# A change to a kernel

A Trainium2 kernel in raw Bass. Each change is traced through the code before it is run; then its result is given, and at the end why.

## The inputs

From the reference program:

~~~python
kernel_name = 'mk_xattn_seq_d4_seqx_r4_5dce55'
~~~

The reference program's inputs, by name, type and shape:

~~~text
x: float32 [2, 1024, 288]
ctx_1152: float32 [2, 154, 288]
mask_BxSxS2_ff0: float32 [2, 1024, 154]
L0_xattn_ln1_g: float32 [288]
L0_xattn_ln1_b: float32 [288]
L0_xattn_wq1: float32 [288, 288]
L0_xattn_bq1: float32 [288]
L0_xattn_wk1: float32 [288, 288]
L0_xattn_bk1: float32 [288]
L0_xattn_wv1: float32 [288, 288]
L0_xattn_bv1: float32 [288]
L0_xattn_wo1: float32 [288, 288]
L0_xattn_bo1: float32 [288]
L0_xattn_ln2_g: float32 [288]
L0_xattn_ln2_b: float32 [288]
L0_xattn_wq2: float32 [288, 288]
L0_xattn_bq2: float32 [288]
L0_xattn_wk2: float32 [288, 288]
L0_xattn_bk2: float32 [288]
L0_xattn_wv2: float32 [288, 288]
L0_xattn_bv2: float32 [288]
L0_xattn_wo2: float32 [288, 288]
L0_xattn_bo2: float32 [288]
L0_xattn_ln3_g: float32 [288]
L0_xattn_ln3_b: float32 [288]
L0_xattn_wfc1: float32 [1152, 288]
L0_xattn_bfc1: float32 [1152]
L0_xattn_wfc2: float32 [288, 1152]
L0_xattn_bfc2: float32 [288]
L1_xattn_ln1_g: float32 [288]
L1_xattn_ln1_b: float32 [288]
L1_xattn_wq1: float32 [288, 288]
L1_xattn_bq1: float32 [288]
L1_xattn_wk1: float32 [288, 288]
L1_xattn_bk1: float32 [288]
L1_xattn_wv1: float32 [288, 288]
L1_xattn_bv1: float32 [288]
L1_xattn_wo1: float32 [288, 288]
L1_xattn_bo1: float32 [288]
L1_xattn_ln2_g: float32 [288]
L1_xattn_ln2_b: float32 [288]
L1_xattn_wq2: float32 [288, 288]
L1_xattn_bq2: float32 [288]
L1_xattn_wk2: float32 [288, 288]
L1_xattn_bk2: float32 [288]
L1_xattn_wv2: float32 [288, 288]
L1_xattn_bv2: float32 [288]
L1_xattn_wo2: float32 [288, 288]
L1_xattn_bo2: float32 [288]
L1_xattn_ln3_g: float32 [288]
L1_xattn_ln3_b: float32 [288]
L1_xattn_wfc1: float32 [1152, 288]
L1_xattn_bfc1: float32 [1152]
L1_xattn_wfc2: float32 [288, 1152]
L1_xattn_bfc2: float32 [288]
L2_xattn_Wq: float32 [288, 288]
L2_xattn_Wk: float32 [288, 288]
L2_xattn_Wv: float32 [288, 288]
L2_xattn_Wo: float32 [288, 288]
L2_xattn_Wk_vip: float32 [288, 288]
L2_xattn_Wv_vip: float32 [288, 288]
L2_xattn_Wo_vip: float32 [288, 288]
L3_xattn_Wq: float32 [288, 288]
L3_xattn_Wk: float32 [288, 288]
L3_xattn_Wv: float32 [288, 288]
L3_xattn_Wo: float32 [288, 288]
L3_xattn_Wk_vip: float32 [288, 288]
L3_xattn_Wv_vip: float32 [288, 288]
L3_xattn_Wo_vip: float32 [288, 288]
~~~

## The kernel

This version passes the check below. Parts that the changes do not touch are left out, as marked.

~~~python
from contextlib import ExitStack
import concourse.bass as bass
from concourse import mybir
F32 = mybir.dt.float32
BF16 = mybir.dt.bfloat16
ALU = mybir.AluOpType
ACT = mybir.ActivationFunctionType
AX = mybir.AxisListType
P = 128
B, S, C = 2, 1024, 288
H, D = 16, 18
FF = 1152
S2 = 154
NVIP = 68
NT = S // P
KC = 96
CT = C // KC
FT = FF // KC
ZR = 9
KZ = KC + ZR
ZQ = 6
KQ = KC + ZQ
QKV = 3 * C
R1 = (QKV + 3 * C + FF) // KC
R2 = C // KC
O_WO, O_Q2, O_O2, O_F1, O_F2 = QKV, QKV + C, QKV + 2 * C, QKV + 3 * C, QKV + 3 * C + FF
OALL = O_F2 + C
MR = 4
SK = MR + 6 * D
VW = 32
MAGIC = 12582912.0
QSCALE = float(D) ** -0.5
def dims(ap, pattern, **sizes):
    return ap.rearrange(pattern, **sizes)
# ... lines 35 to 54 left out
class Stage:
    def __init__(self, name, sem):
        self.acc_ready = sem(f"{name}_acc_ready")
        self.acc_free = sem(f"{name}_acc_free")
        self.x_ready = sem(f"{name}_x_ready")
        self.hi_ready = sem(f"{name}_hi_ready")
        self.r_ready = sem(f"{name}_r_ready")
# ... lines 62 to 67 left out
        self.v_done = sem(f"{name}_v_done")
        self.in_ready = sem(f"{name}_in_ready")
        self.inT_ready = sem(f"{name}_inT_ready")
        self.inT_done = sem(f"{name}_inT_done")
def xattn_stack(nc, x, ctxT, mask, maskT, wrows, wfc2, bias, lng, lnb, wkvT, bkv, w23T, out, scratch):
    with ExitStack() as ctx:
        def sb(name, shape, dt=F32):
            return ctx.enter_context(nc.sbuf_tensor(name, shape, dt))
        def sem(name):
            return ctx.enter_context(nc.semaphore(name))
        xs = sb("xs", [P, B, NT, C])
        weights = sb("weights", [P, (CT * O_F2 + FT * C) // 2])
        w1T = dims(weights[:, 0:CT * O_F2 // 2].bitcast(BF16), "p (c o) -> p c o", c=CT)
# ... lines 81 to 123 left out
        RW = R1 + R2
# ... lines 125 to 134 left out
        MK = S2 // 2
# ... lines 136 to 148 left out
        FQ = (FF + ZR + 1) // 2
        ffq = [arena[:, o + j * FQ:o + (j + 1) * FQ].bitcast(BF16) for j in range(2)]
        o += 2 * FQ
        FP = FT * P // 2
        ffT = [dims(arena[:, o + j * FP:o + (j + 1) * FP].bitcast(BF16), "p (c n) -> p c n", c=FT) for j in range(2)]
        fin = [work[:, j * 2 * C:(j + 1) * 2 * C] for j in range(2)]
        finT = [work[0:KC, 4 * C + j * 6 * P:4 * C + (j + 1) * 6 * P] for j in range(2)]
        ps = ctx.enter_context(nc.psum_tensor("ps", [P, 8, 512], F32))
        def bank(n, parts=P):
            return ps[0:parts, n, :]
        def bank_bf(n, parts=P):
            return ps[0:parts, n, :].bitcast(BF16)
        def heads_of(ap, copies):
            return dims(ap, "p (h d) -> p h d", h=H).unsqueeze(2).to_broadcast([ap.shape[0], H, copies, D])
        def stack_q(j, slot, copies):
            v = stk[:, j % 3, 0, :, MR + slot * D:MR + (slot + copies) * D]
            return dims(v, "p h (r d) -> p h r d", r=copies)
        def stack_k(j, slot, copies, parts=P):
            v = stk[0:parts, j % 3, 1, :, MR:SK]
            v = dims(v, "p h (r d) -> p h r d", r=6)
            return v[:, :, slot:slot + 2 * copies - 1:2, :]
        def stack_psum(first, width=P):
            v = dims(ps[0:SK, first:first + 2, :].bitcast(BF16), "p a (h n) -> p (a h) n", h=H // 2)
            return v[:, :, 0:width]
# ... lines 173 to 211 left out
        kv = {k: {n: sem(f"{k}_{n}") for n in ("kv_begin", "kv_mm", "kv_stk", "kv_tr", "kv_done")}
              for k in ("cross", "vip")}
        st_qkv, st_q2, st_q3 = Stage("qkv", sem), Stage("q2", sem), Stage("q3", sem)
        st_out = Stage("out", sem)
        at_self = Attention("self", sem, [(t * P, P) for t in range(NT)], S, 1, 2)
# ... lines 217 to 220 left out
        def stand(engine, semaphore, value):
            engine.wait_ge(semaphore, value)
            engine.sem_inc(passed[engine.engine.name], 1)
        @block.sync
        def _(sp):
            for b in range(B):
                sp.dma_start(xs[:, b], x[b].rearrange("(t p) c -> p t c", p=P)).then_inc(x_loaded, 16)
            with sp.Fori(0, 2) as l:
                sp.wait_ge(prep_begin, l + 1)
# ... lines 230 to 254 left out
            for b in range(B):
                sp.dma_start(out[b].rearrange("(t p) c -> p t c", p=P), xs[:, b]).then_inc(stored, 16)
            sp.wait_ge(stored, 16 * B)
        @block.gpsimd
        def _(pool):
# ... lines 260 to 269 left out
            def rstd_of(m):
                pool.wait_ge(var_ready, m + 1)
                pool.tensor_tensor(rstd[:, :], vpe[:, :], mhalf[:, :], ALU.pow).then_inc(rstd_ready, 1)
            def add_bias(b, it, c, i, o0):
                stand(pool, scale_ready, it * 5 + c + 1)
                pool.tensor_tensor(xs[:, b], xs[:, b],
                                   bias_row[:, o0:o0 + C].unsqueeze(1).to_broadcast([P, NT, C]),
                                   ALU.add).then_inc(xb_done, 1)
            def head_values(at, src, it):
                def one(h, j, n, first):
                    stand(pool, at.ot_ready, n + 1 if first else n)
                    pool.tensor_copy(vhead[:, j, 0:src.shape[1], 0:D + 1], src[:, :, h, :]).then_inc(at.vh_ready, 1)
                one(0, 0, it * H, True)
                one(1, 1, it * H + 1, False)
                with pool.Fori(1, H // 2) as u_pair:
                    u = pool.snap(u_pair * 2)
                    for j in range(2):
                        one(u + j, j, pool.snap(it * H + u + j), False)
            with pool.Fori(0, 2) as l:
                with pool.Fori(0, B) as b:
# ... lines 290 to 293 left out
                    for t in range(NT):
                        pool.wait_ge(st_qkv.x_ready, g0 + t + 1)
                        pool.tensor_tensor(values[:, t, :, 0:D],
                                           dims(prod[:, t % 2, 2 * C:QKV], "p (h d) -> p h d", h=H),
                                           dims(bias_row[:, 2 * C:QKV], "p (h d) -> p h d", h=H),
                                           ALU.add).then_inc(st_qkv.v_done, 1)
                    pool.drain()
                    head_values(at_self, values, it)
# ... lines 302 to 313 left out
        def _(act):
            act.sem_inc(at_self.exp_done, 2)
            act.sem_inc(at_cross.exp_done, 2)
            act.sem_inc(at_vip.exp_done, 2)
            act.sem_inc(st_qkv.tk_free, 1)
            act.sem_inc(ft_free, 1)
            for s in (at_self, at_cross, at_vip):
                act.sem_inc(s.ot_ready, 1)
            act.wait_ge(consts_ready, 1)
            def scale_rows(n, src):
                act.wait_ge(scale_ready, n + 1)
                for t in range(NT):
                    act.activation(hbuf[:, t], src[:, t], ACT.Identity, bias=magic[:, 0:1],
                                   scale=rs[:, t:t + 1]).then_inc(y_ready, 1)
            def split_hi(st, j, g, keys):
                act.wait_ge(st.x_ready, g + 1)
                if not keys and j >= 3:
                    act.wait_ge(st.tq_ready, g - 2)
                ins = act.activation(stack_q(j, 0, 3), heads_of(prod[:, j % 2, 0:C], 3), ACT.Copy)
                if keys:
                    ins = act.activation(stack_k(j, 1, 3), heads_of(prod[:, j % 2, C:2 * C], 3), ACT.Copy)
                ins.then_inc(st.hi_ready, 1)
            def split_mid(st, j, g, keys):
                act.wait_ge(st.r_ready, g + 1)
                ins = act.activation(stack_q(j, 3, 2), heads_of(prod[:, j % 2, 0:C], 2), ACT.Copy)
                if keys:
                    ins = act.activation(stack_k(j, 2, 2), heads_of(prod[:, j % 2, C:2 * C], 2), ACT.Copy)
                ins.then_inc(st.mid_ready, 1)
            def attend(at, it):
                KT = at.KT
                def exp(n, j, kt):
                    k0, kn = at.key_tiles[kt]
                    slot = (j * KT + kt) % 4
                    act.wait_ge(at.scores_ready, n * KT + kt + 1)
                    act.wait_ge(at.pv_done, n * KT + kt + 1)
                    act.activation(probs[0:kn, slot, :], dims(ps[0:kn, 2 * (kt % 2):2 * (kt % 2) + 2, :], "p a n -> p (a n)"),
                                   ACT.Exp).then_inc(at.exp_done, 1)
                def copy_rows(h, n):
                    act.wait_ge(at.rows_ready, n + 1)
                    act.activation(qstk[0:at.rows, h, :], bank_bf(7, at.rows), ACT.Copy).then_inc(at.rows_done, 1)
                def copy_out(n):
                    w = 256 * at.groups
                    act.wait_ge(at.pv_done, n * KT + KT + 4)
                    act.activation(oT[:, 0:w], ps[:, 6, 0:w], ACT.Copy).then_inc(at.ot_ready, 1)
                def unit(h, n, j, more, before):
                    exp(n, j, 0)
                    if before:
                        copy_out(n - 1)
                    if more:
                        copy_rows(h + 1, n + 1)
                    for kt in range(1, KT):
                        exp(n, j, kt)
                copy_rows(0, it * H)
                unit(0, it * H, 0, True, False)
                unit(1, it * H + 1, 1, True, True)
                with act.Fori(1, H // 2 - 1) as u_pair:
                    u = act.snap(u_pair * 2)
                    for j in range(2):
                        unit(u + j, act.snap(it * H + u + j), j, True, True)
                unit(H - 2, it * H + H - 2, 0, True, True)
                unit(H - 1, it * H + H - 1, 1, False, True)
                copy_out(it * H + H - 1)
            with act.Fori(0, 2) as l:
                act.wait_ge(wscale_ready, l + 1)
                with act.Fori(0, R1 // 6) as r_six:
                    r = act.snap(r_six * 6)
                    for k in range(6):
                        act.activation(wst1[:, r + k], wst1[:, r + k], ACT.Identity, bias=magic[0:KC, 0:1],
                                       scale=wstat[0:KC, 3, bass.ds(r + k, 1)]).then_inc(wy_ready, 1)
                for r in range(R2):
                    act.activation(wst2[:, r], wst2[:, r], ACT.Identity, bias=magic[0:KC, 0:1],
                                   scale=wstat[0:KC, 3, R1 + r:R1 + r + 1]).then_inc(wy_ready, 1)
                with act.Fori(0, B) as b:
                    it = act.snap(l * B + b)
                    scale_rows(it * 5, hbuf)
                    g0 = act.snap(it * NT)
                    for step in range(NT + 3):
                        if 0 <= step - 1 < NT:
                            split_mid(st_qkv, step - 1, g0 + step - 1, True)
                        if step >= 3:
                            t = step - 3
                            act.wait_ge(st_qkv.tk_ready, g0 + t + 1)
                            act.activation(kstk[0:SK, :, t * P:(t + 1) * P], stack_psum(6), ACT.Copy)\
                                .then_inc(st_qkv.tk_free, 1)
                        if step < NT:
                            split_hi(st_qkv, step, g0 + step, True)
                    attend(at_self, it)
                    scale_rows(it * 5 + 1, attn)
                    scale_rows(it * 5 + 2, hbuf)
                    for step in range(NT + 1):
                        if step:
                            split_mid(st_q2, step - 1, g0 + step - 1, False)
                        if step < NT:
                            split_hi(st_q2, step, g0 + step, False)
                    attend(at_cross, it)
                    scale_rows(it * 5 + 3, attn)
                    scale_rows(it * 5 + 4, hbuf)
                    with act.Fori(0, NT // 2) as t_pair:
                        t = act.snap(t_pair * 2)
                        g = [act.snap(it * NT + t + j) for j in range(2)]
                        for j in range(2):
                            act.wait_ge(f_in, g[j] + 1)
                            act.activation(ff[j], ff[j], ACT.Gelu).then_inc(f_out, 1)
                        for j in range(2):
                            act.wait_ge(f_scale, g[j] + 1)
                            act.activation(ff[j], ff[j], ACT.Identity, bias=magic[:, 0:1],
                                           scale=rs2[:, j:j + 1]).then_inc(f_y, 1)
                        for j in range(2):
                            act.wait_ge(ft_ready, g[j] + 1)
                            act.activation(dims(ffT[j][0:KZ], "p c n -> p (c n)"),
                                           dims(ps[0:KZ, 6:8, :].bitcast(BF16), "p a n -> p (a n)")[:, 0:FT * P],
                                           ACT.Copy).then_inc(ft_free, 1)
            with act.Fori(0, 2) as l:
                with act.Fori(0, B) as b:
                    it = act.snap(l * B + b)
                    act.wait_ge(ctx_begin, it + 1)
                    g0 = act.snap(it * NT)
                    for step in range(NT + 2):
                        if step < NT:
                            if step >= 2:
                                act.wait_ge(st_q3.inT_ready, g0 + step - 1)
                            act.activation(fin[step % 2][:, 0:C], xs[:, b, step], ACT.Copy).then_inc(st_q3.in_ready, 1)
                        if step >= 2:
                            split_mid(st_q3, step - 2, g0 + step - 2, False)
                        if 1 <= step <= NT:
                            split_hi(st_q3, step - 1, g0 + step - 1, False)
                    attend(at_vip, it)
                    act.wait_ge(at_vip.a_done, it * H + H + 2)
                    with act.Fori(0, NT // 2) as t_pair:
                        t = act.snap(t_pair * 2)
                        g = [act.snap(it * NT + t + j) for j in range(2)]
                        for j in range(2):
                            act.wait_ge(st_out.inT_ready, g[j] + 1)
                            act.activation(fin[j][:, 0:C], attn[:, t + j], ACT.Copy)
                            act.activation(fin[j][:, C:2 * C], attn_vip[:, t + j], ACT.Copy)\
                                .then_inc(st_out.in_ready, 1)
        @block.tensor
        def _(pe):
            pe.wait_ge(ident_ready, 2)
            pe.wait_ge(consts_ready, 1)
            def transpose_q8(n):
                for t in range(NT):
                    pe.wait_ge(q8_tile, n * NT + t + 1)
                    for c in range(CT - 1):
                        k = 2 * (t % 4) + c
                        ins = pe.transpose(bank_bf(t // 4, KC)[:, k * P:(k + 1) * P],
                                           q8[:, t, c * KC:(c + 1) * KC], ident[:, :])
                    if t % 4 == 3:
                        ins.then_inc(q8t_psum, 1)
                pe.wait_ge(q8_ready, n + 1)
                for t in range(NT):
                    ins = pe.transpose(bank_bf(2, KQ)[:, t * P:(t + 1) * P], q8[:, t, (CT - 1) * KC:], ident[:, :])
                ins.then_inc(q8t_psum, 1)
            def linear(t, dst, o0, width):
                for c in range(CT):
                    k = KQ if c == CT - 1 else KC
                    ins = pe.matmul(dst, q8T[0:k, c, t, :], w1T[0:k, c, o0:o0 + width],
                                    start=(c == 0), stop=(c == CT - 1))
                return ins
            def transpose_stack(st, j, g, which, first, ready, free):
                pe.wait_ge(free, g + 1)
                for h in range(H):
                    ins = pe.transpose(stack_psum(first)[:, h], stk[:, j % 3, which, h, :], ident[:, :])
                ins.then_inc(ready, 1)
            def project_out(n, o0, idx):
                with pe.Fori(0, NT // 2) as t_pair:
                    t = pe.snap(t_pair * 2)
                    for j in range(2):
                        g = pe.snap(idx * NT + t + j)
                        pe.wait_ge(q8t_ready, n * 3 + 3)
                        pe.wait_ge(lin_free, g + 1)
                        linear(t + j, ps[:, 2 * j, 0:C], o0, C).then_inc(lin_ready, 1)
            def keys_values(kind, it, loaded, need, weights_of):
                s = kv[kind]
                at = at_cross if kind == "cross" else at_vip
                pe.wait_ge(loaded, need)
                pe.wait_ge(s["kv_begin"], it + 1)
                for kt, (k0, kn) in enumerate(at.key_tiles):
                    for which in range(2):
                        for c in range(CT):
                            ins = pe.matmul(ps[0:kn, 2 * kt + which, 0:C], ctxT_sb[:, c, k0:k0 + kn],
                                            weights_of(kt, which, c), start=(c == 0), stop=(c == CT - 1))
                    ins.then_inc(s["kv_mm"], 1)
                for kt, (k0, kn) in enumerate(at.key_tiles):
                    pe.wait_ge(s["kv_stk"], it * 2 + kt + 1)
                    for h in range(H):
                        ins = pe.transpose(stack_psum(4 + 2 * kt, kn)[:, h], stk[0:kn, kt, 1, h, :], ident[0:kn, 0:kn])
                    ins.then_inc(s["kv_tr"], 1)
            def attend(at, it, kk):
                KT, NP1 = at.KT, at.steps
                per = NP1 // KT
                def pass1(h, n, i):
                    pe.wait_ge(at.pass1_free, n * NP1 + i + 1)
                    if at.key_len == S:
                        t, half = i // 2, i % 2
                        ins = pe.matmul(bank(4 + i % 2), qstk[0:SK, h, t * P:(t + 1) * P],
                                        kk[0:SK, h, half * 512:(half + 1) * 512], start=True, stop=True)
                    else:
                        for k in range(2):
                            t = 2 * i + k
                            ins = pe.matmul(ps[:, 4 + i % 2, 256 * k:256 * k + S2], qstk[0:SK, h, t * P:(t + 1) * P],
                                            kk[0:SK, h, 0:S2], start=True, stop=True)
                    ins.then_inc(at.pass1_ready, 1)
                def rows(n, j):
                    pe.wait_ge(at.parts_ready, n + 1)
                    for t in range(NT):
                        ins = pe.transpose(bank_bf(7, at.rows)[:, t * P:(t + 1) * P],
                                           mparts[:, j, t, 0:at.rows], ident[:, :])
                    ins.then_inc(at.rows_ready, 1)
                def scores(h, n, kt):
                    k0, kn = at.key_tiles[kt]
                    pe.wait_ge(at.exp_done, n * KT + kt + 1)
                    for half in range(2):
                        dst = ps[0:kn, 2 * (kt % 2) + half, :]
                        masked_too = at is at_cross
                        ins = pe.matmul(dst, kk[0:SK, h, k0:k0 + kn], qstk[0:SK, h, half * 512:(half + 1) * 512],
                                        start=True, stop=not masked_too)
                        if masked_too:
                            for r in range(3):
# ... lines 533 to 535 left out
                def products(n, j, kt):
# ... lines 537 to 544 left out
                    for q in range(4):
                        ins = pe.matmul(ps[32 * q:32 * q + VW, 6, o0:o0 + S // 4],
                                        vhead[0:kn, j, kt, :], probs[0:kn, slot, q * S // 4:(q + 1) * S // 4],
                                        start=first, stop=(at.groups == 2 or kt == KT - 1), skip_group_check=True)
                    ins.then_inc(at.pv_done, 1)
                def turn_out(n):
                    pe.wait_ge(at.ot_ready, n + 2)
                    for k in range(2 * at.groups):
                        ins = pe.transpose(ps[:, 7, k * P:(k + 1) * P], oT[:, k * P:(k + 1) * P], identf[:, :])
                    ins.then_inc(at.otr_ready, 1)
# ... lines 555 to 567 left out
                            products(n - 1, 1 - j, KT - 1)
                        if kt == 0 and more:
                            pe.wait_ge(at.a_done, n + 1)
                            rows(n + 1, 1 - j)
                        if kt == min(2, KT - 1) and before:
                            if more:
                                pe.wait_ge(at.rows_done, n + 2)
                            else:
                                pe.wait_ge(at.a_done, n + 1)
                            turn_out(n - 1)
                n0 = pe.snap(it * H)
                for i in range(NP1):
                    pass1(0, n0, i)
                for i in range(NP1):
                    pass1(1, n0 + 1, i)
                pe.wait_ge(at.a_done, n0 + 2)
                rows(n0, 0)
                unit(0, n0, 0, True, True, False)
                unit(1, n0 + 1, 1, True, True, True)
                with pe.Fori(1, H // 2 - 1) as u_pair:
                    u = pe.snap(u_pair * 2)
                    for j in range(2):
                        unit(u + j, pe.snap(it * H + u + j), j, True, True, True)
                unit(H - 2, n0 + H - 2, 0, False, True, True)
                unit(H - 1, n0 + H - 1, 1, False, False, True)
                products(n0 + H - 1, 1, KT - 1)
                pe.wait_ge(at.a_done, n0 + H + 1)
                turn_out(n0 + H - 1)
            with pe.Fori(0, 2) as l:
                stand(pe, wscale_ready, l + 1)
                pe.transpose(ps[0:R1 + R2, 4, 0:KC], wstat[0:KC, 2, :], identf[0:KC, 0:KC]).then_inc(swt_psum, 1)
                stand(pe, qw_ready, 2 * l + 1)
                with pe.Fori(0, R1 // 2) as r_pair:
                    r = pe.snap(r_pair * 2)
                    for j in range(2):
                        pe.wait_ge(wt_free, l * R1 + r + j + 1)
                        for c in range(CT):
                            ins = pe.matmul(ps[0:KZ, j, c * KC:(c + 1) * KC], qw1[:, r + j, c * KC:c * KC + KZ],
                                            ident[0:KC, 0:KC], start=True, stop=True)
                        ins.then_inc(wt_ready, 1)
                stand(pe, qw_ready, 2 * l + 2)
                for r in range(R2):
                    pe.wait_ge(wt2_free, l * R2 + r + 1)
                    for c in range(FT):
                        ins = pe.matmul(ps[0:KZ, 5 + c // 4, (c % 4) * KC:(c % 4 + 1) * KC],
                                        qw2[:, r, c * KC:c * KC + KZ], ident[0:KC, 0:KC], start=True, stop=True)
                    ins.then_inc(wt2_ready, 1)
                with pe.Fori(0, B) as b:
                    it = pe.snap(l * B + b)
                    transpose_q8(it * 5)
                    g0 = pe.snap(it * NT)
                    pe.wait_ge(q8t_ready, it * 15 + 3)
                    for step in range(NT + 2):
                        if step < NT:
                            j = step % 2
                            pe.wait_ge(st_qkv.acc_free, g0 + step + 1)
                            linear(step, ps[:, 2 * j, 0:432], 0, 432)
                            linear(step, ps[:, 2 * j + 1, 0:432], 432, 432).then_inc(st_qkv.acc_ready, 1)
                        if step >= 2:
                            t = step - 2
                            pe.wait_ge(st_qkv.stk_ready, g0 + t + 1)
                            transpose_stack(st_qkv, t, g0 + t, 0, 4, st_qkv.tq_ready, st_qkv.tq_free)
                            transpose_stack(st_qkv, t, g0 + t, 1, 6, st_qkv.tk_ready, st_qkv.tk_free)
                    pe.wait_ge(st_qkv.tq_free, it * NT + NT + 1)
                    pe.wait_ge(st_qkv.tk_free, it * NT + NT + 1)
                    attend(at_self, it, kstk)
                    transpose_q8(it * 5 + 1)
                    project_out(it * 5 + 1, O_WO, it * 2)
                    keys_values("cross", it, cross_loaded, it * 80 + 80,
                                lambda kt, which, c: wkv[:, c, which * C:(which + 1) * C])
                    transpose_q8(it * 5 + 2)
                    pe.wait_ge(q8t_ready, (it * 5 + 2) * 3 + 3)
                    for step in range(NT + 2):
                        if step < NT:
                            pe.wait_ge(st_q2.acc_free, g0 + step + 1)
                            linear(step, ps[:, 2 * (step % 2), 0:C], O_Q2, C).then_inc(st_q2.acc_ready, 1)
                        if step >= 2:
                            t = step - 2
                            pe.wait_ge(st_q2.stk_ready, g0 + t + 1)
                            transpose_stack(st_q2, t, g0 + t, 0, 4 + 2 * (t % 2), st_q2.tq_ready, st_q2.tq_free)
                    pe.wait_ge(st_q2.tq_free, it * NT + NT + 2)
                    pe.wait_ge(kv["cross"]["kv_done"], it * 2 + 2)
                    pe.wait_ge(mask_parts, it + 1)
                    attend(at_cross, it, kstk2)
                    transpose_q8(it * 5 + 3)
                    project_out(it * 5 + 3, O_O2, it * 2 + 1)
                    transpose_q8(it * 5 + 4)
                    with pe.Fori(0, NT // 2) as t_pair:
                        t = pe.snap(t_pair * 2)
                        g = [pe.snap(it * NT + t + j) for j in range(2)]
                        pe.wait_ge(q8t_ready, (it * 5 + 4) * 3 + 3)
                        for j in range(2):
                            pe.wait_ge(f_free, g[j] + 1)
                            for k in range(3):
                                w = FF // 3
                                ins = linear(t + j, ps[:, 3 * j + k, 0:w], O_F1 + k * w, w)
                            ins.then_inc(f1_ready, 1)
                        for j in range(2):
                            pe.wait_ge(f_q, g[j] + 1)
                            pe.wait_ge(ft_free, g[j] + 1)
                            for c in range(FT):
                                ins = pe.transpose(bank_bf(6 + c // 8, KZ)[:, (c % 8) * P:(c % 8 + 1) * P],
                                                   ffq[j][:, c * KC:c * KC + KZ], ident[:, :])
                            ins.then_inc(ft_ready, 1)
                        for j in range(2):
                            pe.wait_ge(ft_free, g[j] + 2)
                            for c in range(FT):
                                k = KZ if c == FT - 1 else KC
                                ins = pe.matmul(ps[:, 3 * j, 0:C], ffT[j][0:k, c, :], w2T[0:k, c, :],
                                                start=(c == 0), stop=(c == FT - 1))
                            ins.then_inc(f2_ready, 1)
            with pe.Fori(0, 2) as l:
                with pe.Fori(0, B) as b:
                    it = pe.snap(l * B + b)
                    pe.wait_ge(w23_loaded, l * 16 + 16)
                    keys_values("vip", it, ctx_loaded, it * 16 + 16,
                                lambda kt, which, c: w23[0:KC, c, (3 + 2 * kt + which) * C:(4 + 2 * kt + which) * C])
                    g0 = pe.snap(it * NT)
                    for step in range(NT + 3):
                        if step < NT:
                            j = step % 2
                            pe.wait_ge(st_q3.in_ready, g0 + step + 1)
                            if step >= 2:
                                pe.wait_ge(st_q3.x_ready, g0 + step - 1)
                            for c in range(CT):
                                ins = pe.transpose(ps[0:KC, j, c * P:(c + 1) * P], fin[j][:, c * KC:(c + 1) * KC], identf[:, :])
                            ins.then_inc(st_q3.inT_ready, 1)
                        if 1 <= step <= NT:
                            j = (step - 1) % 2
                            pe.wait_ge(st_q3.inT_done, g0 + step)
                            for c in range(CT):
                                ins = pe.matmul(ps[:, 2 + j, 0:C], finT[j][:, c * P:(c + 1) * P], w23[0:KC, c, 0:C],
                                                start=(c == 0), stop=(c == CT - 1))
                            ins.then_inc(st_q3.acc_ready, 1)
                        if step >= 3:
                            t = step - 3
                            pe.wait_ge(st_q3.stk_ready, g0 + t + 1)
                            transpose_stack(st_q3, t, g0 + t, 0, 4 + 2 * (t % 2), st_q3.tq_ready, st_q3.tq_free)
                    pe.wait_ge(st_q3.tq_free, it * NT + NT + 2)
                    pe.wait_ge(kv["vip"]["kv_done"], it * 2 + 2)
                    attend(at_vip, it, kstk2)
                    with pe.Fori(0, NT // 2) as t_pair:
                        t = pe.snap(t_pair * 2)
                        g = [pe.snap(it * NT + t + j) for j in range(2)]
                        for j in range(2):
                            pe.wait_ge(st_out.in_ready, g[j] + 1)
                            pe.wait_ge(st_out.acc_free, g[j] + 1)
                            for c in range(2 * CT):
                                ins = pe.transpose(ps[0:KC, 2 * j + c // 4, (c % 4) * P:(c % 4 + 1) * P],
                                                   fin[j][:, c * KC:(c + 1) * KC], identf[:, :])
                            ins.then_inc(st_out.inT_ready, 1)
                        for j in range(2):
                            pe.wait_ge(st_out.inT_done, g[j] + 1)
                            for c in range(2 * CT):
                                o0 = C + (c // CT) * C
                                ins = pe.matmul(ps[:, 4 + j, 0:C], finT[j][:, c * P:(c + 1) * P],
                                                w23[0:KC, c % CT, o0:o0 + C], start=(c == 0), stop=(c == 2 * CT - 1))
                            ins.then_inc(st_out.acc_ready, 1)
        @block.vector
        def _(dve):
            for s in (at_self, at_cross, at_vip):
                dve.sem_inc(s.pass1_free, 2)
                dve.sem_inc(s.a_done, 2)
                dve.sem_inc(s.pv_done, 4)
            for s in (st_qkv, st_q2, st_q3):
                if s is not st_q3:
                    dve.sem_inc(s.acc_free, 2)
                dve.sem_inc(s.tq_free, 1 if s is st_qkv else 2)
            dve.sem_inc(st_out.acc_free, 2)
            dve.sem_inc(st_out.inT_ready, 2)
            dve.sem_inc(st_qkv.v_done, 2)
            dve.sem_inc(lin_free, 2)
            dve.sem_inc(f_free, 2)
            dve.sem_inc(wt_free, 2)
            dve.sem_inc(wt2_free, 1)
            dve.memset(magic[:, :], MAGIC)
            dve.memset(stk[:, :, :, :, 0:MR], 0.0)
            dve.memset(values2[:, :, :, :], 1.0)
            dve.drain()
            dve.memset(stk[:, :, 1, :, 0:2], 1.0).then_inc(consts_ready, 1)
            dve.wait_ge(x_loaded, 16 * B)
            def integer_parts(dst, whole, left, n):
                wide = [whole.shape[0], whole.shape[1], 3]
                ins = dve.tensor_copy(dst[:, :, 0:3], whole.unsqueeze(2).to_broadcast(wide))
                dve.drain()
                if n == 3:
                    dve.tensor_tensor(left, whole, dst[:, :, 0], ALU.subtract)
                ins = dve.tensor_tensor(dst[:, :, 3:6], whole.unsqueeze(2).to_broadcast(wide), dst[:, :, 0:3], ALU.subtract)
                if n == 3:
                    dve.drain()
                    ins = dve.tensor_tensor(dst[:, :, 6:9], left.unsqueeze(2).to_broadcast(wide), dst[:, :, 3:6], ALU.subtract)
                return ins
# ... lines 760 to 777 left out
            def weight_integers(w, qw, a, b, width):
                dve.drain()
                dve.tensor_scalar(qw[:, :, 0:width], w, -128.0, 127.0, ALU.max, ALU.min)
                z, left = wstat[0:KC, 4, a:b], [wstat[0:KC, k, a:b] for k in (6, 7)]
                zdst = dims(qw[:, :, width:width + ZR], "p r (i k) -> p r i k", i=3)
                for k, src in enumerate((z, left[0], left[1])):
                    ins = dve.tensor_copy(zdst[:, :, :, k], src.unsqueeze(2).to_broadcast([KC, b - a, 3]))
                    if k < 2:
                        dve.drain()
                        dve.tensor_tensor(left[k], src, zdst[:, :, 0, k], ALU.subtract)
                        dve.drain()
                ins.then_inc(qw_ready, 1)
            def quantise(n, src, norm=None):
                if norm:
# ... lines 792 to 808 left out
                    src = hbuf
                dve.tensor_reduce(amax[:, :], src, AX.X, ALU.max, apply_absolute_value=True)
                dve.drain()
                dve.tensor_scalar(sc[:, :], amax[:, :], 1.0 / 127.0, 1e-8, ALU.mult, ALU.add)
# ... lines 813 to 826 left out
            def leftover(st, j, g, keys):
                dve.wait_ge(st.hi_ready, g + 1)
                ins = dve.tensor_tensor(dims(prod[:, j % 2, 0:C], "p (h d) -> p h d", h=H), dims(prod[:, j % 2, 0:C], "p (h d) -> p h d", h=H),
                                        stack_q(j, 0, 1)[:, :, 0], ALU.subtract)
                if keys:
                    ins = dve.tensor_tensor(dims(prod[:, j % 2, C:2 * C], "p (h d) -> p h d", h=H), dims(prod[:, j % 2, C:2 * C], "p (h d) -> p h d", h=H),
                                            stack_k(j, 1, 1)[:, :, 0], ALU.subtract)
                ins.then_inc(st.r_ready, 1)
            def low_part(st, j, g, keys):
                dve.wait_ge(st.mid_ready, g + 1)
                ins = dve.tensor_tensor(stack_q(j, 5, 1)[:, :, 0], dims(prod[:, j % 2, 0:C], "p (h d) -> p h d", h=H),
                                        stack_q(j, 3, 1)[:, :, 0], ALU.subtract)
                if keys:
                    ins = dve.tensor_tensor(stack_k(j, 0, 1)[:, :, 0], dims(prod[:, j % 2, C:2 * C], "p (h d) -> p h d", h=H),
                                            stack_k(j, 2, 1)[:, :, 0], ALU.subtract)
                ins.then_inc(st.stk_ready, 1)
            def copy_queries(st, t, g):
                first = 4 if st is st_qkv else 4 + 2 * (t % 2)
                dve.wait_ge(st.tq_ready, g + 1)
                dve.tensor_copy(qstk[0:SK, :, t * P:(t + 1) * P], stack_psum(first)).then_inc(st.tq_free, 1)
            def project_out(b, idx, m, o0):
                stand(dve, xb_done, m + 1)
                with dve.Fori(0, NT // 2) as t_pair:
# ... lines 850 to 856 left out
                    for j in range(2):
                        dve.tensor_tensor(xs[:, b, t + j], xs[:, b, t + j], prod[:, j, 0:C], ALU.add)
                    dve.drain()
            def keys_values(kind, it):
                s = kv[kind]
                at = at_cross if kind == "cross" else at_vip
                dve.drain().then_inc(s["kv_begin"], 1)
                for kt, (k0, kn) in enumerate(at.key_tiles):
                    dve.wait_ge(s["kv_mm"], it * 2 + kt + 1)
                    keys, vals = ps[0:kn, 2 * kt, 0:C], ps[0:kn, 2 * kt + 1, 0:C]
                    kx = prod[0:kn, kt, 0:C]
                    kh = dims(kx, "p (h d) -> p h d", h=H)
                    vh = dims(vals, "p (h d) -> p h d", h=H)
                    if kind == "cross":
                        dve.tensor_tensor(kx, keys, bkv_sb[0:kn, 0:C], ALU.add)
                        dve.tensor_tensor(values2[0:kn, kt, :, 0:D], vh, dims(bkv_sb[0:kn, C:2 * C], "p (h d) -> p h d", h=H), ALU.add)
                    else:
                        dve.tensor_copy(kx, keys)
                        dve.tensor_copy(values2[0:kn, kt, :, 0:D], vh)
                    dve.drain()
                    dve.tensor_copy(stack_k(kt, 1, 3, kn), heads_of(kx, 3))
                    dve.drain()
                    dve.tensor_tensor(kh, kh, stack_k(kt, 1, 1, kn)[:, :, 0], ALU.subtract)
                    dve.drain()
                    dve.tensor_copy(stack_k(kt, 2, 2, kn), heads_of(kx, 2))
                    dve.drain()
                    dve.tensor_tensor(stack_k(kt, 0, 1, kn)[:, :, 0], kh, stack_k(kt, 2, 1, kn)[:, :, 0], ALU.subtract)\
                        .then_inc(s["kv_stk"], 1)
                for kt, (k0, kn) in enumerate(at.key_tiles):
                    dve.wait_ge(s["kv_tr"], it * 2 + kt + 1)
                    dve.tensor_copy(kstk2[0:SK, :, k0:k0 + kn], stack_psum(4 + 2 * kt, kn)).then_inc(s["kv_done"], 1)
            def attend(at, it, outs):
# ... lines 889 to 921 left out
                def normalise(h, n):
                    dve.wait_ge(at.otr_ready, n + 1)
                    o = [dims(ps[:, 7, k * 256:(k + 1) * 256], "p (a q w) -> p q a w", a=2, w=VW) for k in range(at.groups)]
                    r = [dims(rec[:, k], "p (q a) -> p q a", a=2) for k in range(at.groups)]
                    for k in range(at.groups):
                        dve.reciprocal(r[k], o[k][:, :, :, D])
                    dve.drain()
                    for k in range(at.groups):
                        dst = dims(outs[k][:, :, bass.ds(h * D, D)], "p (q a) d -> p q a d", a=2)
                        ins = dve.tensor_tensor(dst, o[k][:, :, :, 0:D], r[k].unsqueeze(3).to_broadcast([P, 4, 2, D]), ALU.mult)
                    ins.then_inc(at.a_done, 1)
                def unit(h, n, j, ahead, before):
                    cut = NP1 // 2 if KT > 2 else NP1
                    if ahead:
                        for i in range(cut):
                            pass1(n + 2, j, i)
                    if before:
                        normalise(h - 1, n - 1)
                    if ahead:
                        for i in range(cut, NP1):
                            pass1(n + 2, j, i)
                        parts(j)
                n0 = dve.snap(it * H)
                for j in range(2):
                    for i in range(NP1):
                        pass1(n0 + j, j, i)
                    parts(j)
                unit(0, n0, 0, True, False)
                unit(1, n0 + 1, 1, True, True)
                with dve.Fori(1, H // 2 - 1) as u_pair:
                    u = dve.snap(u_pair * 2)
                    for j in range(2):
                        unit(u + j, dve.snap(it * H + u + j), j, True, True)
                unit(H - 2, n0 + H - 2, 0, False, True)
                unit(H - 1, n0 + H - 1, 1, False, True)
                normalise(H - 1, n0 + H - 1)
                dve.drain()
            with dve.Fori(0, 2) as l:
# ... lines 960 to 988 left out
                for row in (sw_row, bias_row):
                    for o0 in (0, O_Q2):
                        dve.tensor_scalar(row[:, o0:o0 + C], row[:, o0:o0 + C], QSCALE, None, ALU.mult)
                dve.drain()
                with dve.Fori(0, B) as b:
                    it = dve.snap(l * B + b)
                    quantise(it * 5, xs[:, b], (it * 3, 0, 1e-6))
                    g0 = dve.snap(it * NT)
                    for step in range(NT + 3):
                        j = step % 2
                        if 0 <= step - 2 < NT:
                            low_part(st_qkv, step - 2, g0 + step - 2, True)
                        if step >= 3:
                            copy_queries(st_qkv, step - 3, g0 + step - 3)
                        if step < NT:
                            if step < 2:
                                dve.drain()
                            else:
                                dve.wait_ge(st_qkv.stk_ready, g0 + step - 1)
                            dve.wait_ge(st_qkv.acc_ready, g0 + step + 1)
                            dve.wait_ge(st_qkv.v_done, g0 + step + 1)
                            dve.scalar_tensor_tensor(out=dims(prod[:, j], "p (a n) -> p a n", a=2), in0=ps[:, 2 * j:2 * j + 2, 0:432],
                                                     scalar=sc[:, step:step + 1], in1=dims(sw_row[:, 0:QKV], "p (a n) -> p a n", a=2),
                                                     op0=ALU.mult, op1=ALU.mult).then_inc(st_qkv.acc_free, 1)
                        if 0 <= step - 1 < NT:
                            leftover(st_qkv, step - 1, g0 + step - 1, True)
                        if step < NT:
                            dve.wait_ge(st_qkv.acc_free, g0 + step + 3)
                            dve.tensor_tensor(prod[:, j, 0:2 * C], prod[:, j, 0:2 * C], bias_row[:, 0:2 * C], ALU.add)\
                                .then_inc(st_qkv.x_ready, 1)
                    attend(at_self, it, [attn])
                    dve.drain().then_inc(cross_begin, 1)
# ... lines 1021 to 1031 left out
                    dve.drain()
                    quantise(it * 5 + 2, xs[:, b], (it * 3 + 1, 1, 1e-5))
                    for step in range(NT + 3):
                        j = step % 2
                        if 0 <= step - 2 < NT:
                            low_part(st_q2, step - 2, g0 + step - 2, False)
                        if step >= 3:
                            copy_queries(st_q2, step - 3, g0 + step - 3)
                        if step < NT:
                            if step < 2:
                                dve.drain()
                            else:
                                dve.wait_ge(st_q2.stk_ready, g0 + step - 1)
                            dve.wait_ge(st_q2.acc_ready, g0 + step + 1)
                            dve.scalar_tensor_tensor(out=prod[:, j, 0:C], in0=ps[:, 2 * j, 0:C],
                                                     scalar=sc[:, step:step + 1], in1=sw_row[:, O_Q2:O_Q2 + C],
                                                     op0=ALU.mult, op1=ALU.mult).then_inc(st_q2.acc_free, 1)
                        if 0 <= step - 1 < NT:
                            leftover(st_q2, step - 1, g0 + step - 1, False)
                        if step < NT:
                            dve.wait_ge(st_q2.acc_free, g0 + step + 3)
                            dve.tensor_tensor(prod[:, j, 0:C], prod[:, j, 0:C], bias_row[:, O_Q2:O_Q2 + C], ALU.add)\
                                .then_inc(st_q2.x_ready, 1)
                    attend(at_cross, it, [attn])
                    quantise(it * 5 + 3, attn)
                    project_out(b, it * 2 + 1, it * 3 + 1, O_O2)
                    dve.drain()
                    quantise(it * 5 + 4, xs[:, b], (it * 3 + 2, 2, 1e-5))
                    stand(dve, xb_done, it * 3 + 3)
                    with dve.Fori(0, NT // 2) as t_pair:
# ... lines 1062 to 1072 left out
                        for j in range(2):
                            dve.wait_ge(f_out, g[j] + 1)
                            dve.tensor_reduce(amax2[:, j:j + 1], ff[j], AX.X, ALU.max, apply_absolute_value=True)
                            dve.drain()
                            dve.tensor_scalar(sc2[:, j:j + 1], amax2[:, j:j + 1], 1.0 / 127.0, 1e-8, ALU.mult, ALU.add)
# ... lines 1078 to 1090 left out
                        for j in range(2):
                            dve.tensor_tensor(xs[:, b, t + j], xs[:, b, t + j], prod[:, j, 0:C], ALU.add)
                        dve.drain()
                    dve.drain()
# ... lines 1095 to 1097 left out
            with dve.Fori(0, 2) as l:
                dve.drain().then_inc(layer_begin, 1)
                with dve.Fori(0, B) as b:
# ... lines 1101 to 1104 left out
                    for step in range(NT + 4):
                        if step < NT:
                            j = step % 2
                            dve.wait_ge(st_q3.inT_ready, g0 + step + 1)
                            dve.tensor_copy(finT[j][:, 0:CT * P], ps[0:KC, j, 0:CT * P]).then_inc(st_q3.inT_done, 1)
                        if 0 <= step - 3 < NT:
                            low_part(st_q3, step - 3, g0 + step - 3, False)
                        if step >= 4:
                            copy_queries(st_q3, step - 4, g0 + step - 4)
                        elif step == 3:
                            dve.drain()
                        if 1 <= step <= NT:
                            j = (step - 1) % 2
                            if step >= 3:
                                dve.wait_ge(st_q3.stk_ready, g0 + step - 2)
                            dve.wait_ge(st_q3.acc_ready, g0 + step)
                            dve.tensor_scalar(prod[:, j, 0:C], ps[:, 2 + j, 0:C], QSCALE, None, ALU.mult).then_inc(st_q3.x_ready, 1)
                        if 0 <= step - 2 < NT:
                            leftover(st_q3, step - 2, g0 + step - 2, False)
                    attend(at_vip, it, [attn, attn_vip])
                    with dve.Fori(0, NT // 2) as t_pair:
                        t = dve.snap(t_pair * 2)
                        g = [dve.snap(it * NT + t + j) for j in range(2)]
                        for j in range(2):
                            dve.wait_ge(st_out.inT_ready, g[j] + 3)
                            dve.tensor_copy(finT[j][:, 0:512], ps[0:KC, 2 * j, :])
                            dve.tensor_copy(finT[j][:, 512:768], ps[0:KC, 2 * j + 1, 0:256]).then_inc(st_out.inT_done, 1)
                        for j in range(2):
                            dve.wait_ge(st_out.acc_ready, g[j] + 1)
                            dve.tensor_tensor(xs[:, b, t + j], xs[:, b, t + j], ps[:, 4 + j, 0:C], ALU.add).then_inc(st_out.acc_free, 1)
            dve.drain().then_inc(x_final, 1)
_INS = ["x", "ctxT", "mask", "maskT", "wrows", "wfc2", "bias", "lng", "lnb", "wkvT", "bkv", "w23T"]
def kernel(**inputs):
# ... lines 1138 to 1141 left out
    def both(names):
        return np.stack([np.concatenate([a[f"L{n}_xattn_{w}"] for w in names], axis=0) for n in (0, 1)])
    def across(layers, names):
        return np.stack([np.concatenate([a[f"L{n}_xattn_{w}"].T for w in names], axis=1) for n in layers])
# ... lines 1146 to 1161 left out
    for name in _INS:
        v = np.ascontiguousarray(arrays[name])
        named[f"in_{name}_dram"] = v
        args.append(nc.dram_tensor(f"in_{name}_dram", v.shape, mybir.dt.from_np(v.dtype), kind="ExternalInput").ap())
    out = nc.dram_tensor("out_dram", (B, S, C), F32, kind="ExternalOutput").ap()
    scratch = nc.dram_tensor("weight_scales_dram", (1, OALL), F32, kind="Internal").ap()
# ... lines 1168 to 1171 left out
~~~

## The check

Each version is built for the chip and then run in the instruction-level simulator with its race detector on. The run must end, and the outputs must be finite and agree with the reference within bounds. A version can fail by a data race, a semaphore race, a deadlock, NaN or inf, wrong values, a read of memory that it has not written, or a refusal by the build. The simulator fills memory that was never written with NaN and refuses most reads of bytes that still belong to an earlier tile.

## Change 1, to the kernel above

~~~diff
--- before.py
+++ after.py
@@ -388,13 +388,13 @@
                     scale_rows(it * 5, hbuf)
                     g0 = act.snap(it * NT)
                     for step in range(NT + 3):
-                        if 0 <= step - 1 < NT:
-                            split_mid(st_qkv, step - 1, g0 + step - 1, True)
                         if step >= 3:
                             t = step - 3
                             act.wait_ge(st_qkv.tk_ready, g0 + t + 1)
                             act.activation(kstk[0:SK, :, t * P:(t + 1) * P], stack_psum(6), ACT.Copy)\
                                 .then_inc(st_qkv.tk_free, 1)
+                        if 0 <= step - 1 < NT:
+                            split_mid(st_qkv, step - 1, g0 + step - 1, True)
                         if step < NT:
                             split_hi(st_qkv, step, g0 + step, True)
                     attend(at_self, it)
@@ -617,12 +617,13 @@
                     transpose_q8(it * 5)
                     g0 = pe.snap(it * NT)
                     pe.wait_ge(q8t_ready, it * 15 + 3)
-                    for step in range(NT + 2):
-                        if step < NT:
-                            j = step % 2
-                            pe.wait_ge(st_qkv.acc_free, g0 + step + 1)
-                            linear(step, ps[:, 2 * j, 0:432], 0, 432)
-                            linear(step, ps[:, 2 * j + 1, 0:432], 432, 432).then_inc(st_qkv.acc_ready, 1)
+                    for step in range(-1, NT + 2):
+                        if step + 1 < NT:
+                            t = step + 1
+                            j = t % 2
+                            pe.wait_ge(st_qkv.acc_free, g0 + t + 1)
+                            linear(t, ps[:, 2 * j, 0:432], 0, 432)
+                            linear(t, ps[:, 2 * j + 1, 0:432], 432, 432).then_inc(st_qkv.acc_ready, 1)
                         if step >= 2:
                             t = step - 2
                             pe.wait_ge(st_qkv.stk_ready, g0 + t + 1)
@@ -637,10 +638,11 @@
                                 lambda kt, which, c: wkv[:, c, which * C:(which + 1) * C])
                     transpose_q8(it * 5 + 2)
                     pe.wait_ge(q8t_ready, (it * 5 + 2) * 3 + 3)
-                    for step in range(NT + 2):
-                        if step < NT:
-                            pe.wait_ge(st_q2.acc_free, g0 + step + 1)
-                            linear(step, ps[:, 2 * (step % 2), 0:C], O_Q2, C).then_inc(st_q2.acc_ready, 1)
+                    for step in range(-1, NT + 2):
+                        if step + 1 < NT:
+                            t = step + 1
+                            pe.wait_ge(st_q2.acc_free, g0 + t + 1)
+                            linear(t, ps[:, 2 * (t % 2), 0:C], O_Q2, C).then_inc(st_q2.acc_ready, 1)
                         if step >= 2:
                             t = step - 2
                             pe.wait_ge(st_q2.stk_ready, g0 + t + 1)
@@ -683,17 +685,20 @@
                     keys_values("vip", it, ctx_loaded, it * 16 + 16,
                                 lambda kt, which, c: w23[0:KC, c, (3 + 2 * kt + which) * C:(4 + 2 * kt + which) * C])
                     g0 = pe.snap(it * NT)
-                    for step in range(NT + 3):
-                        if step < NT:
-                            j = step % 2
-                            pe.wait_ge(st_q3.in_ready, g0 + step + 1)
-                            if step >= 2:
-                                pe.wait_ge(st_q3.x_ready, g0 + step - 1)
+                    for step in range(-1, NT + 3):
+                        if step + 1 < NT:
+                            t = step + 1
+                            j = t % 2
+                            pe.wait_ge(st_q3.in_ready, g0 + t + 1)
+                            if t >= 2:
+                                pe.wait_ge(st_q3.inT_done, g0 + t - 1)
                             for c in range(CT):
                                 ins = pe.transpose(ps[0:KC, j, c * P:(c + 1) * P], fin[j][:, c * KC:(c + 1) * KC], identf[:, :])
                             ins.then_inc(st_q3.inT_ready, 1)
                         if 1 <= step <= NT:
                             j = (step - 1) % 2
+                            if step >= 3:
+                                pe.wait_ge(st_q3.x_ready, g0 + step - 2)
                             pe.wait_ge(st_q3.inT_done, g0 + step)
                             for c in range(CT):
                                 ins = pe.matmul(ps[:, 2 + j, 0:C], finT[j][:, c * P:(c + 1) * P], w23[0:KC, c, 0:C],
~~~

### Trace

1. Hunks in diff order.
 - ACT, qkv loop: `split_mid(st_qkv, step - 1, ...)` moves behind the `kstk` copy. Touches `stk`, `prod`, PSUM banks 6-7, `tk_ready`, `tk_free`, `r_ready`, `mid_ready`.
 - PE, qkv loop: starts at -1; `linear` runs one tile further ahead of the stack transposes. Touches banks 0-3, `acc_free`, `acc_ready`.
 - PE, q2 loop: the same shift. Touches banks 0 and 2.
 - PE, q3 loop: starts at -1; the `fin` transpose runs one tile further ahead, its `x_ready` wait becomes `inT_done`, and an `x_ready` wait is put before the projection. Touches banks 0-3, `fin`, `finT`, `in_ready`, `inT_ready`, `inT_done`, `x_ready`, `acc_ready`.

2. ACT hunk: can the slot `stk[:, j % 3]` be overwritten early? `split_hi` with keys at step 3 writes slot 0, last read by the transposes of tile 0. ACT step 3 still waits `tk_ready >= g0 + 1` before it, and PE issues the query transposes before the key transposes. The Trainium skill's TensorE page says matmuls complete in program order, and its PE-transpose part describes a transpose as a matmul, so both reads are done. `split_mid` of tile 2 writes slot 2, unused by tile 0. At step 7 (middle) the wait covers tile 4, and `split_hi(7)` reuses slot 1 = 4 % 3. At the last step, 10, only the copy of tile 7 remains. The slot is safe.

3. ACT hunk: can the earlier wait block? Tile 0's key transpose needs `stk_ready >= g0 + 1`, from `low_part(0)` at DVE step 2, which needs `mid_ready` from ACT step 1. ACT step 3 therefore depends only on earlier ACT work. In general ACT step s needs mid(s-3), issued at ACT step s-2. The key transpose also needs `tk_free >= g0 + t + 1`; with the initial 1 that is copy t-1, one ACT step earlier. No cycle there.

4. PE qkv hunk: slots. `linear(0)` at step -1 fills banks 0-1, `linear(1)` at step 0 fills banks 2-3. `linear(2)` at step 1 waits `acc_free >= g0 + 3`; with the initial 2 that is the evacuation of tile 0. `linear(3)` at step 2 needs the evacuation of tile 1. The last, `linear(7)` at step 6, waits g0+8, the evacuation of tile 5. Banks are free each time. The transposes still cover t = 0 to 7 at steps 2 to 9, and `t` is reassigned before them.

5. PE qkv hunk: does `linear(3)` ahead of transpose 0 block? The evacuation of tile 1 is at DVE step 1, and `low_part(0)` at DVE step 2, so the added prerequisite lies earlier on DVE than what the transpose already needed. For tile t, `linear(t+3)` needs the DVE evacuation of t+1, before `low_part(t)` at DVE step t+2. The `v_done` wait of tile t+1 needs Pool's tile t-1, which follows `x_ready` of t-1. Progress continues, and the first `transpose_q8` results in banks 0-2 are still covered by the `q8t_ready` wait.

6. PE q2 hunk: `linear(t)` writes bank 0 or 2 with `acc_free >= g0 + t + 1`, the evacuation of t-2. Stack transposes use banks 4-5 or 6-7 with `tq_free`, initially 2, so a pair is reused after copy t-2. ACT's `split_hi(3)` waits `tq_ready >= g0 + 1`, served at PE step 2 after `linear(3)`, whose need is the evacuation of tile 1 at DVE step 1. This closes as step 5 did.

7. PE q3 hunk: PSUM reuse. Transposing tile 2 into bank 0 waits `inT_done >= g0 + 1`, DVE's copy of tile 0 out of bank 0. The projection at step 3 writes bank 2 with tile 2 and waits `x_ready >= g0 + 1`, the evacuation of tile 0. At step 8 it writes bank 3 with tile 7 and waits g0+6, tile 5. Banks 0-3 from `keys_values` were read before `kv_stk`, which PE waited for. Those replacement waits cover the banks.

8. PE q3 hunk: can `finT[j]` be overwritten early? The transpose of tile u now precedes the projection of u-2, so `inT_ready` of u no longer covers that read. But DVE at step u-1 waited `acc_ready >= g0 + u - 1`, the projection of u-2, before its copy of tile u at step u. For u = 2 that is `acc_ready >= g0 + 1` at DVE step 1. The read is ordered. `fin[0]` for tile 2 is written after ACT waits `inT_ready >= g0 + 1`, also fine.

9. PE q3 hunk: is `in_ready` served in time? First pass, it = 0, g0 = 0:
 - PE step -1: waits `in_ready >= 1`, from ACT step 0; transposes tile 0.
 - PE step 0: waits `in_ready >= 2`, from the first line of ACT step 1; transposes tile 1. No projection, since `1 <= step` is false.
 - PE step 1: t = 2, waits `in_ready >= 3`, and only afterwards reaches the projection of tile 0.
 The third `in_ready` increment is ACT step 2's `act.activation(fin[step % 2][:, 0:C], ...)`.

10. What stands before ACT step 2? ACT step 1 ends with `split_hi(st_q3, step - 1, g0 + step - 1, False)`, i.e. tile 0, whose first line is `act.wait_ge(st.x_ready, g + 1)`: `x_ready >= 1`. That increment is DVE step 1's `dve.tensor_scalar(prod[:, j, 0:C], ps[:, 2 + j, 0:C], ...)`, after `dve.wait_ge(st_q3.acc_ready, g0 + step)`: `acc_ready >= 1`. `acc_ready` comes from the projection of tile 0, behind PE's own `in_ready >= 3` wait in the same step. The chain is PE in_ready 3 → ACT x_ready 1 → DVE acc_ready 1 → PE.

11. Could a credit break it? The printed start-up increments give `st_q3` only `tq_free` 2; the loop over stages skips `acc_free` for q3, and ACT's start-up list holds no q3 semaphore. PE's queue may pull weight loads ahead, but the TensorE page keeps matmuls in order, so the projection cannot pass. In the old loop PE step 1 needed only `in_ready >= 2` and then projected tile 0, so ACT could reach step 2. The left-out lines of `attend` and Pool do not stand between these waits.

12. Weighing: the first three hunks hold in slots, banks and order, and the q3 replacement waits cover their data. The q3 lookahead asks for tile 2's input before tile 0's projection, while ACT produces that input only after tile 0's projection has been evacuated. This cycle holds on every schedule, at the first q3 pass after the main layers. No race was found earlier. The forecast is a deadlock.

Verdict before the run: it deadlocks (chance of passing: 3 in 100).

### Result

The version deadlocked.

~~~text
DeadlockException: Deadlock detected!
simulate(): machine quiescent with 7 timeline(s) still parked — deadlock:
  Core 0: PE waits for ACT, ACT waits for DVE, DVE waits for PE.
  The program has branches, so an instruction said to be still to come may never run.
  Core 0: PE is stuck at I-4963 (EventSemaphore, just before kernel.py:696): q3_in_ready (Sem198) is 2 and must be >= 3. ACT I-1272 (Activation, kernel.py:435) adds 1 on each pass of its loop, and ACT is stuck in that loop at I-1285; 7 more instructions would add to it.
  Core 0: ACT is stuck at I-1285 (Activation, kernel.py:332): q3_x_ready (Sem188) is 0 and must be >= 1. DVE I-7850 (TensorScalarPtr, kernel.py:1126) would add 1, but DVE is stuck at it; 7 more instructions would add to it.
  Core 0: DVE is stuck at I-7850 (TensorScalarPtr, kernel.py:1126): q3_acc_ready (Sem186) is 0 and must be >= 1. PE I-4970 (Matmult, kernel.py:704) would add 1, but comes 6 instructions after I-4963, where PE is stuck; 7 more instructions would add to it.
  Core 0: PL is stuck at I-397 (EventSemaphore, just before kernel.py:281): vip_ot_ready (Sem249) is 1 and must be >= 2. ACT I-1415 (Activation, kernel.py:357) would add 1, but comes 54 instructions after I-1285, where ACT is stuck; 5 more instructions would add to it.
  Core 0: SP is stuck at I-8289 (FusedRegOps, just before kernel.py:253): ctx_begin (Sem142) is 1 and must be >= 2. DVE I-7801 (Drain, just before kernel.py:879) adds 1 on each pass of its loop, and DVE is stuck in that loop at I-7850.
~~~

## Trying a fix

Steps 9 and 10 found this cycle: `q3_in_ready` 2 of 3 on PE, `q3_x_ready` 0 of 1 on ACT, `q3_acc_ready` 0 of 1 on DVE. ACT must fill tile 2 before `split_hi` of tile 0. Swapping PE's blocks would restore the old order.

~~~diff
--- before.py
+++ after.py
@@ -429,9 +429,10 @@
                     act.wait_ge(ctx_begin, it + 1)
                     g0 = act.snap(it * NT)
-                    for step in range(NT + 2):
-                        if step < NT:
-                            if step >= 2:
-                                act.wait_ge(st_q3.inT_ready, g0 + step - 1)
-                            act.activation(fin[step % 2][:, 0:C], xs[:, b, step], ACT.Copy).then_inc(st_q3.in_ready, 1)
+                    for step in range(-1, NT + 2):
+                        if step + 1 < NT:
+                            t = step + 1
+                            if t >= 2:
+                                act.wait_ge(st_q3.inT_ready, g0 + t - 1)
+                            act.activation(fin[t % 2][:, 0:C], xs[:, b, t], ACT.Copy).then_inc(st_q3.in_ready, 1)
                         if step >= 2:
                             split_mid(st_q3, step - 2, g0 + step - 2, False)
~~~

ACT step 1 now fills tile 2 after `inT_ready >= g0 + 1`, served at PE step -1, so `in_ready` reaches 3 before the `x_ready` wait. Later, ACT step s needs only DVE step s-1 and the projection at PE step s-1. Both `fin` slots keep their reuse wait, and eight increments remain per pass. The remaining risk is a race in the deeper q3 pipeline or a hidden fault after it; neither shows in the printed order. Chance of passing: 91 in 100.

The patched version passed the check.

The run confirms that the wait cycle is gone with all hunks together; no hunk was run alone, and the patched version was not run on a chip. The patch cures the fault and gives up no part of the change. "Swapping PE's blocks would restore the old order" is true only of `fin` transposes against projections. "ACT step s needs only DVE step s-1" is false: its `split_hi` needs DVE step s's `x_ready`, which needs the projection of tile s-1 at PE step s, and its `split_mid` needs DVE step s's `r_ready`. There is still no cycle, since PE step s asks only for tile s+1, which ACT step s fills before those waits.

## Why change 1 failed

The deciding rule comes from the code: a wait before a piece of work may not ask for a count whose producer first waits on that same work. Before the change, PE asked for tile 2's input only after it had issued tile 0's projection, and that order protected these lines. A chip would likely hang as well: these are real semaphore waits, and the Trainium skill's hang guide lists an unsatisfiable set of semaphore waits as a cause.

The trace in hindsight. Steps 9 to 11 decided it, and they hold. `ctx_begin` at 1 confirms the first q3 pass, as step 12 said. The failing run got through both main layers, which settles in the simulator the progress doubts of steps 3, 5 and 6 for the qkv and q2 loops. Steps 7 and 8, on q3 banks and `finT`, were argued for the failing version, which never reached the reuses from tile 2 on; the patched version keeps the same PE waits and passes. Step 11 set aside the unprinted lines of `attend` and Pool, and the message bears this out, since its cycle runs through printed waits.

To carry over. When a consumer's lookahead in a software pipeline across engines is deepened, write out for the first trips which producer step gives each awaited count, and check that nothing the producer executes before giving that count, in that step or an earlier one, waits, directly or through another engine, on work the consumer now issues later.
